# A change to a kernel

A Trainium2 kernel in Tile for eight cores. Each change is traced through the code before it is run; then its result is given, and at the end why.

## The inputs

From the reference program:

~~~python
kernel_name = 'mk_macaron_d1_jaxref_r8_27e66d'
~~~

The reference program's inputs, by name, type and shape, before any split over the cores:

~~~text
L0_attn_x: bfloat16 [8, 256, 256]
L0_attn_w_q: bfloat16 [256, 256]
L0_attn_w_k: bfloat16 [256, 256]
L0_attn_w_v: bfloat16 [256, 256]
L0_attn_w_o: bfloat16 [256, 256]
L0_attn_gate: bfloat16 [1]
L0_attn_memories: bfloat16 [4, 256, 256]
L0_attn_memory_norms: bfloat16 [4, 256]
L0_ffn_w_gate: bfloat16 [256, 64]
L0_ffn_w_shared_up: bfloat16 [256, 128]
L0_ffn_w_shared_down: bfloat16 [64, 256]
L0_ffn_w_up: bfloat16 [64, 256, 64]
L0_ffn_w_down: bfloat16 [64, 32, 256]
~~~

## The kernel

This version passes the check below.

~~~python
import concourse.tile as tile
from concourse import bass, mybir
from concourse.kernels.custom_comms.mesh import tile_mesh_allgather_device
BF = mybir.dt.bfloat16
F32 = mybir.dt.float32
ACT = mybir.ActivationFunctionType
OP = mybir.AluOpType
AX = mybir.AxisListType
GROUPS = [list(range(8))]
def input_shard_spec():
    return {"L0_attn_x": (("core_a", "core_b", "hbm"), None, None)}
class K:
    def __init__(self, tc, ins, outs):
        self.tc, self.nc, self.outs = tc, tc.nc, outs
        self.ins = {k: v[tuple(slice(None) for _ in v.shape)] for k, v in ins.items()}
    def ps(self, shape, dtype=F32, name="ps"):
        return self.psum.tile(shape, dtype, name=name, tag="ps")
    def mm(self, out, lhsT, rhs, start, stop=True):
        return self.nc.tensor.matmul(out, lhsT, rhs, start=start, stop=stop, skip_group_check=True)
    def loads(self):
        nc, ins = self.nc, self.ins
        W = self.wp
        self.x0 = W.tile([128, 2, 256], BF, name="x0")
        xs = ins["L0_attn_x"].flatten_outer_dims().rearrange("(t p) c -> p t c", p=128)
        nc.sync.dma_start(out=self.x0[:, 0, :], in_=xs[:, 0, :])
        nc.scalar.dma_start(out=self.x0[:, 1, :], in_=xs[:, 1, :])
        self.wg = W.tile([128, 2, 64], BF, name="wg")
        nc.scalar.dma_start(out=self.wg[:], in_=ins["L0_ffn_w_gate"].rearrange("(p j) e -> p j e", j=2))
        self.wut, self.wu, self.wd = [], [], []
        for q in range(8):
            t = W.tile([128, 8, 2, 64], BF, name=f"wu{q}")
            src = ins["L0_ffn_w_up"][8 * q:8 * q + 8].rearrange("e (p j) h -> p e j h", j=2)
            nc.sync.dma_start(out=t[:], in_=src)
            self.wut.append(t)
            self.wu.append(W.tile([128, 2, 2, 8, 32], BF, name=f"wr{q}"))
        self.wsu = W.tile([128, 2, 128], BF, name="wsu")
        nc.scalar.dma_start(out=self.wsu[:], in_=ins["L0_ffn_w_shared_up"].rearrange("(p j) e -> p j e", j=2))
        self.wsd = W.tile([128, 256], BF, name="wsd")
        nc.gpsimd.memset(self.wsd[64:128, :], 0.0)
        nc.scalar.dma_start(out=self.wsd[0:64, :], in_=ins["L0_ffn_w_shared_down"])
        self.gate = W.tile([128, 1], BF, name="gate")
        nc.scalar.dma_start(out=self.gate[:], in_=ins["L0_attn_gate"].unsqueeze(0).to_broadcast([128, 1]))
        self.nrm = W.tile([4, 256], BF, name="nrm")
        nc.scalar.dma_start(out=self.nrm[:], in_=ins["L0_attn_memory_norms"])
        for q in range(4):
            t = W.tile([128, 4, 256], BF, name=f"wd{q}")
            src = ins["L0_ffn_w_down"][16 * q:16 * q + 16].flatten_outer_dims().rearrange("(k p) c -> p k c", p=128)
            nc.sync.dma_start(out=t[:], in_=src)
            self.wd.append(t)
        self.wn = {}
        for n in ("w_q", "w_k", "w_v", "w_o"):
            t = W.tile([128, 2, 256], BF, name="n" + n)
            nc.sync.dma_start(out=t[:], in_=ins["L0_attn_" + n].rearrange("(t p) c -> p t c", p=128))
            self.wn[n] = t
        self.mem = W.tile([128, 4, 2, 256], BF, name="mem")
        nc.sync.dma_start(out=self.mem[:], in_=ins["L0_attn_memories"].rearrange("m (t p) e -> p m t e", p=128))
    def relay(self, q):
        for j in range(2):
            self.nc.vector.tensor_copy(out=self.wu[q][:, j], in_=self.wut[q][:, :, j, :].rearrange("p e (v h) -> p v e h", v=2))
    def consts(self):
        nc, C = self.nc, self.cp
        g = nc.gpsimd
        U32 = mybir.dt.uint32
        self.junk = C.tile([128, 512], BF, name="junk")
        nc.vector.memset(self.junk[:], 0.5)
        self.eps = C.tile([128, 1], F32, name="eps")
        nc.vector.memset(self.eps[:], 1e-5)
        one = C.tile([128, 128], F32, name="one")
        g.memset(one[:], 1.0)
        self.ones32 = one
        self.id32 = C.tile([128, 128], F32, name="id32")
        g.affine_select(out=self.id32[:], in_=one[:], pattern=[[-1, 128]], compare_op=OP.is_equal, fill=0.0, base=0, channel_multiplier=1)
        tri = C.tile([8, 8], BF, name="tri")
        g.affine_select(out=tri[:], in_=one[0:8, 0:8], pattern=[[1, 8]], compare_op=OP.is_gt, fill=0.0, base=0, channel_multiplier=-1)
        self.id = C.tile([128, 128], BF, name="idb")
        g.tensor_copy(out=self.id[:], in_=self.id32[:])
        self.um = C.tile([128, 257], BF, name="um")
        g.memset(self.um[:, 128:257], 1.0)
        g.affine_select(out=self.um[:, 0:128], in_=one[:], pattern=[[1, 128]], compare_op=OP.is_gt, fill=0.0, base=0, channel_multiplier=-1)
        self.onesb = self.um[:, 256:257]
        pid = nc.vector.partition_id()
        self.ind = C.tile([8, 1], BF, name="ind")
        nc.vector.tensor_copy(out=self.ind[:], in_=tri[:, bass.ds(pid, 1)])
        self.wm = C.tile([128, 256], BF, name="wm")
        g.memset(self.wm[64:128, :], 0.0)
        self.hs = C.tile([128, 256], BF, name="hs")
        g.memset(self.hs[64:128, :], 0.0)
        self.sel = C.tile([128, 16, 4, 32], BF, name="sel")
        g.tensor_copy(out=self.sel[:].rearrange("p k a b -> p (k a) b"), in_=self.id[:, 0:64].unsqueeze(2).to_broadcast([128, 64, 32]))
        NEG = -1.0e9
        zero = C.tile([128, 128], BF, name="zero")
        g.memset(zero[:], 0.0)
        self.mqk = C.tile([128, 128], BF, name="mqk")
        self.mkq = C.tile([128, 128], BF, name="mkq")
        g.affine_select(out=self.mqk[:], in_=zero[:], pattern=[[-1, 128]], compare_op=OP.is_ge, fill=NEG, base=0, channel_multiplier=1)
        g.affine_select(out=self.mkq[:], in_=zero[:], pattern=[[1, 128]], compare_op=OP.is_ge, fill=NEG, base=0, channel_multiplier=-1)
        self.aug = C.tile([128, 1], F32, name="aug")
        a4 = C.tile([128, 4], F32, name="a4")
        g.affine_select(out=a4[:], in_=one[:, 0:4], pattern=[[-32, 4]], compare_op=OP.is_equal, fill=0.0, base=-16, channel_multiplier=1)
        nc.vector.tensor_reduce(out=self.aug[:], in_=a4[:], axis=AX.X, op=OP.add)
        self.wqp = C.tile([128, 2, 16, 32], BF, name="wqp")
        g.memset(self.wqp[:].bitcast(U32), 0)
        self.wkp = C.tile([128, 2, 16, 32], BF, name="wkp")
        g.memset(self.wkp[:].bitcast(U32), 0)
        self.negm = C.tile([128, 3, 4, 4, 32], BF, name="negm")
        g.memset(self.negm[:].bitcast(U32), 0)
        self.vaug = C.tile([128, 2, 16, 17], BF, name="vaug")
        g.memset(self.vaug[:, :, :, 16], 1.0)
    def warm(self, n):
        p = self.ps([128, 512], name="wu")
        for k in range(n):
            self.mm(p[:], self.junk[:, 0:128], self.junk[:], start=(k == 0))
    def attn_weights(self):
        nc, C = self.nc, self.cp
        self.wqT = C.tile([128, 2, 256], BF, name="wqT")
        self.wvT = C.tile([128, 2, 256], BF, name="wvT")
        self.woT = C.tile([128, 2, 256], BF, name="woT")
        for n in ("w_q", "w_k", "w_v", "w_o"):
            src = self.wn[n]
            p = self.ps([128, 2, 256], BF, name="wT")
            for j in range(2):
                for t in range(2):
                    blk = src[:, t, j::2] if n != "w_o" else src[:, t, j * 128:(j + 1) * 128]
                    nc.tensor.transpose(p[:, j, t * 128:(t + 1) * 128], blk, self.id[:])
            if n == "w_q":
                nc.scalar.copy(out=self.wqT[:], in_=p[:])
                nc.gpsimd.tensor_scalar_mul(out=self.wqp[:, :, :, 0:16], in0=self.wqT[:].rearrange("p j (h d) -> p j h d", d=16), scalar1=0.25)
            elif n == "w_k":
                nc.scalar.copy(out=self.wkp[:, :, :, 0:16], in_=p[:].rearrange("p j (h d) -> p j h d", d=16))
            elif n == "w_v":
                nc.scalar.copy(out=self.wvT[:], in_=p[:])
            else:
                nc.scalar.copy(out=self.woT[:], in_=p[:])
        self.nT = C.tile([128, 2, 4], BF, name="nT")
        p = self.ps([128, 2, 4], BF, name="pn")
        for t in range(2):
            nc.tensor.transpose(p[:, t, :], self.nrm[:, t * 128:(t + 1) * 128], self.id[0:4, 0:4])
        nc.vector.tensor_copy(out=self.nT[:], in_=p[:])
    def gates(self):
        nc, C = self.nc, self.cp
        self.g = C.tile([128, 2], F32, name="g")
        nc.scalar.activation(out=self.g[:, 0:1], in_=self.gate[:], func=ACT.Exp, scale=-1.0)
        nc.scalar.activation(out=self.g[:, 1:2], in_=self.gate[:], func=ACT.Exp, scale=1.0)
        nc.vector.tensor_scalar_add(out=self.g[:], in0=self.g[:], scalar1=1.0)
        nc.vector.reciprocal(out=self.g[:], in_=self.g[:])
    def norm(self, x, tag, want32):
        nc, S = self.nc, self.sp
        dt = F32 if want32 else BF
        ident = self.id32 if want32 else self.id
        xn = S.tile([128, 2, 256], dt, name="xn" + tag)
        st = S.tile([128, 2, 6], F32, name="st")
        mv = S.tile([128, 2, 2], F32, name="mv")
        rs = S.tile([128, 2], F32, name="rs")
        xT = S.tile([128, 2, 256], BF, name="xT" + tag)
        xT32 = S.tile([128, 2, 256], F32, name="xT32") if want32 else None
        for t in range(2):
            nc.vector.bn_stats(out=st[:, t, :], in_=x[:, t, :])
            nc.vector.bn_aggr(out=mv[:, t, :], in_=st[:, t, :])
            nc.scalar.activation(out=rs[:, t:t + 1], in_=mv[:, t, 1:2], func=ACT.Ln, bias=self.eps[:])
            nc.scalar.activation(out=rs[:, t:t + 1], in_=rs[:, t:t + 1], func=ACT.Exp, scale=-0.5)
            nc.vector.tensor_scalar(out=xn[:, t, :], in0=x[:, t, :], scalar1=mv[:, t, 0:1], scalar2=rs[:, t:t + 1], op0=OP.subtract, op1=OP.mult)
            p = self.ps([128, 2, 128], dt, name="xTp")
            for j in range(2):
                nc.tensor.transpose(p[:, j, :], xn[:, t, j::2], ident[:])
            nc.scalar.copy(out=xT[:, :, t * 128:(t + 1) * 128], in_=p[:])
            if want32:
                nc.vector.tensor_copy(out=xT32[:, :, t * 128:(t + 1) * 128], in_=p[:])
        return xT, xT32
    def route(self, xT32, li):
        nc, S = self.nc, self.sp
        lg = self.ps([128, 2, 64], name="lg")
        for t in range(2):
            for j in range(2):
                self.mm(lg[:, t, :], xT32[:, j, t * 128:(t + 1) * 128], self.wg32[:, j, :], start=(t == 0 and j == 0))
        s = S.tile([128, 2, 64], F32, name="s")
        nc.scalar.activation(out=s[:], in_=lg[:], func=ACT.Exp, scale=-1.0)
        nc.scalar.preload_act_table_set("silu_and_others")
        nc.vector.tensor_scalar_add(out=s[:], in0=s[:], scalar1=1.0)
        nc.vector.reciprocal(out=s[:], in_=s[:])
        top = S.tile([128, 2, 8], F32, name="top")
        mask = S.tile([128, 2, 64], BF, name="mask")
        ws = S.tile([128, 2, 64], F32, name="ws")
        den = S.tile([128, 2], F32, name="den")
        w = S.tile([128, 2, 64], BF, name="w")
        for t in range(2):
            nc.vector.max(out=top[:, t, :], in_=s[:, t, :])
        for t in range(2):
            nc.vector.tensor_scalar(out=mask[:, t, :], in0=s[:, t, :], scalar1=top[:, t, 5:6], scalar2=None, op0=OP.is_ge)
        cp = self.ps([1, 64], name="cp")
        for t in range(2):
            self.mm(cp[:], self.onesb, mask[:, t, :], start=(t == 0))
        cnt = S.tile([1, 64], BF, name=f"cnt{li}")
        nc.vector.tensor_copy(out=cnt[:], in_=cp[:])
        allc = S.tile([8, 64], BF, name=f"allc{li}")
        tile_mesh_allgather_device(self.tc, allc[:], cnt[:], "R p f -> S (R p) f", replica_groups=GROUPS)
        for t in range(2):
            nc.vector.scalar_tensor_tensor(out=ws[:, t, :], in0=s[:, t, :], scalar=top[:, t, 5:6], in1=s[:, t, :], op0=OP.is_ge, op1=OP.mult, accum_out=den[:, t:t + 1])
        nc.vector.reciprocal(out=den[:], in_=den[:])
        for t in range(2):
            nc.vector.tensor_scalar_mul(out=w[:, t, :], in0=ws[:, t, :], scalar1=den[:, t:t + 1])
        pos = self.ps([64, 256], name="pos")
        self.mm(pos[:, 0:256], mask[:, 0, :], self.um[:, 0:256], start=True)
        self.mm(pos[:, 128:256], mask[:, 1, :], self.um[:, 0:128], start=False)
        wT = self.ps([64, 256], name="wT")
        for t in range(2):
            self.mm(wT[:, t * 128:(t + 1) * 128], w[:, t, :], self.id[:], start=(t == 0))
        wTs = S.tile([64, 256], F32, name="wTs")
        nc.vector.tensor_copy(out=wTs[:], in_=wT[:])
        poss = S.tile([64, 256], F32, name="poss")
        nc.scalar.copy(out=poss[:], in_=pos[:])
        return allc, wTs, poss
    def up(self, kk, xT):
        nc, S = self.nc, self.sp
        gp = self.ps([128, 2, 256], name="gp")
        vp = self.ps([128, 2, 256], name="vp")
        wu = self.wu[kk]
        for dst, gv in ((gp, 0), (vp, 1)):
            for m in range(2):
                for j in range(2):
                    self.mm(dst[:, m, :], wu[:, j, gv, 4 * m:4 * m + 4, :].rearrange("p a b -> p (a b)"), xT[:, j, :], start=(m == 0 and j == 0))
        sg = S.tile([128, 2, 256], BF, name="sg", bufs=3)
        nc.scalar.activation(out=sg[:], in_=gp[:], func=ACT.Silu)
        hk = S.tile([128, 2, 256], BF, name=f"h{kk}")
        nc.vector.tensor_mul(out=hk[:], in0=sg[:], in1=vp[:])
        return hk
    def ffn(self, x, li, out_dt, tail):
        nc, S = self.nc, self.sp
        xT, xT32 = self.norm(x, "f", True)
        if li == 0:
            self.relay(0)
        h = [self.up(0, xT)]
        allc, wTs, poss = self.route(xT32, li)
        for kk in range(1, 8):
            if li == 0:
                self.relay(kk)
            h.append(self.up(kk, xT))
        sh = self.ps([64, 2, 256], name="sh")
        for hlf in range(2):
            for j in range(2):
                self.mm(sh[:, hlf, :], self.wsu[:, j, hlf * 64:(hlf + 1) * 64], xT[:, j, :], start=(hlf == 0 and j == 0))
        sgs = S.tile([64, 256], BF, name="sgs")
        nc.scalar.activation(out=sgs[:], in_=sh[:, 1, :], func=ACT.Silu)
        nc.scalar.preload_act_table_set("natural_log_exp_and_others")
        nc.vector.tensor_mul(out=self.hs[0:64, :], in0=sgs[:], in1=sh[:, 0, :])
        bp = self.ps([64, 1], name="bp")
        self.mm(bp[:], allc[:], self.ind[:], start=True)
        thr = S.tile([64, 1], F32, name="thr")
        nc.vector.tensor_scalar(out=thr[:], in0=bp[:], scalar1=-1.0, scalar2=128.0, op0=OP.mult, op1=OP.add)
        wm = self.wm
        nc.vector.scalar_tensor_tensor(out=wm[0:64, :], in0=poss[:], scalar=thr[:], in1=wTs[:], op0=OP.is_lt, op1=OP.mult)
        acc = [self.ps([128, 256], name=f"acc{t}") for t in range(2)]
        for t in range(2):
            self.mm(acc[t][:], self.hs[:, t * 128:(t + 1) * 128], self.wsd[:], start=True, stop=False)
        for kk in range(8):
            wb = self.ps([128, 2, 256], name="wb")
            for m in range(2):
                self.mm(wb[:, m, :], self.sel[:, 2 * kk + m].rearrange("e a b -> e (a b)"), wm[:], start=(m == 0))
            nc.vector.tensor_mul(out=h[kk][:], in0=h[kk][:], in1=wb[:])
        SPLIT = 5
        def down(kk, t):
            for m in range(2):
                k = 2 * kk + m
                self.mm(acc[t][:], h[kk][:, m, t * 128:(t + 1) * 128], self.wd[k // 4][:, k % 4, :], start=False, stop=(k == 15))
        for kk in range(SPLIT):
            for t in range(2):
                down(kk, t)
        y = S.tile([128, 2, 256], out_dt, name=f"y{li}")
        for t in range(2):
            for kk in range(SPLIT, 8):
                down(kk, t)
            nc.vector.scalar_tensor_tensor(out=y[:, t, :], in0=acc[t][:], scalar=0.5, in1=x[:, t, :], op0=OP.mult, op1=OP.add)
            if tail is not None:
                tail(y, t)
        return y
    def attention(self, x1):
        nc, S = self.nc, self.sp
        xT, _ = self.norm(x1, "a", False)
        qp = S.tile([128, 4, 256], BF, name="qp")
        kp = S.tile([128, 4, 256], BF, name="kp")
        for ii in range(2):
            for dst, w in ((qp, self.wqp), (kp, self.wkp)):
                p = self.ps([128, 2, 256], name="qkp")
                for m in range(2):
                    i = 2 * ii + m
                    for j in range(2):
                        self.mm(p[:, m, :], w[:, j, 4 * i:4 * i + 4, :].rearrange("p a b -> p (a b)"), xT[:, j, :], start=(m == 0 and j == 0))
                if dst is qp:
                    nc.scalar.copy(out=dst[:, 2 * ii:2 * ii + 2, :], in_=p[:])
                else:
                    nc.vector.tensor_scalar_add(out=dst[:, 2 * ii:2 * ii + 2, :], in0=p[:], scalar1=self.aug[:])
        qa = [None] * 4
        pr = [[None] * 4 for _ in range(4)]
        loc = S.tile([128, 2, 16, 16], BF, name="loc")
        def scores(i, lhs, rhs, m):
            ps = []
            for j in range(4):
                p = self.ps([128, 3, 128], name="sc")
                self.mm(p[:, 0::2, :], self.id[:], m[:].unsqueeze(1).to_broadcast([128, 2, 128]), start=True, stop=False)
                ps.append(p)
            return ps
        def maxes(i):
            ps = scores(i, qp, kp, self.mqk)
            for b in range(2):
                for j in range(4):
                    r = slice(32 * j, 32 * j + 32)
                    if b == 0:
                        self.mm(ps[j][:, 1:3, :], qp[r, i, 128:256], kp[r, i, :], start=False, stop=False)
                    else:
                        self.mm(ps[j][:, 0, :], qp[r, i, 0:128], kp[r, i, 0:128], start=False)
            for j in range(4):
                nc.vector.tensor_reduce(out=self.negm[:, :, i, j, 16], in_=ps[j][:], axis=AX.X, op=OP.max, negate=True)
            nc.vector.tensor_tensor(out=self.negm[:, 1, i, :, 16], in0=self.negm[:, 1, i, :, 16], in1=self.negm[:, 2, i, :, 16], op=OP.min)
            p = self.ps([128, 256], name="qa")
            for j in range(2):
                self.mm(p[:], self.wqp[:, j, 4 * i:4 * i + 4, :].rearrange("p a b -> p (a b)"), xT[:, j, :], start=(j == 0), stop=False)
            for t in range(2):
                self.mm(p[:, t * 128:(t + 1) * 128], self.negm[:, t, i].rearrange("p a b -> p (a b)"), self.id[:], start=False)
            qa[i] = S.tile([128, 256], BF, name=f"qa{i}")
            nc.scalar.copy(out=qa[i][:], in_=p[:])
        def probs(i):
            ps = scores(i, kp, qa[i], self.mkq)
            for b in range(2):
                for j in range(4):
                    r = slice(32 * j, 32 * j + 32)
                    if b == 0:
                        self.mm(ps[j][:, 0:2, :], kp[r, i, 0:128], qa[i][r, :], start=False, stop=False)
                    else:
                        self.mm(ps[j][:, 2, :], kp[r, i, 128:256], qa[i][r, 128:256], start=False)
            for j in range(4):
                pr[i][j] = S.tile([128, 3, 128], BF, name=f"p{i}{j}")
                nc.scalar.activation(out=pr[i][j][:], in_=ps[j][:], func=ACT.Exp)
        def values(i):
            av = self.ps([128, 2, 4, 17], name="av")
            first = True
            for t in range(2):
                for j in range(4):
                    h = 4 * i + j
                    for kt in range(t + 1):
                        self.mm(av[:, t, j, :], pr[i][j][:, t + kt, :], self.vaug[:, kt, h, :], start=first, stop=(kt == t))
                        first = False
            rs = S.tile([128, 2, 4], F32, name="rsum", bufs=2)
            nc.vector.reciprocal(out=rs[:], in_=av[:, :, :, 16])
            nc.vector.tensor_mul(out=loc[:, :, 4 * i:4 * i + 4, :], in0=av[:, :, :, 0:16], in1=rs[:].unsqueeze(3).to_broadcast([128, 2, 4, 16]))
        maxes(0)
        vp = self.ps([128, 2, 256], name="vpp")
        for t in range(2):
            for j in range(2):
                self.mm(vp[:, t, :], xT[:, j, t * 128:(t + 1) * 128], self.wvT[:, j, :], start=(t == 0 and j == 0))
        nc.scalar.activation(out=self.vaug[:, :, :, 0:16], in_=vp[:].rearrange("p t (h d) -> p t h d", d=16), func=ACT.Copy, scale=self.g[:, 1:2])
        qf = self.ps([128, 2, 256], name="qf")
        for m in range(2):
            for j in range(2):
                self.mm(qf[:, m, :], self.wqT[:, j, m * 128:(m + 1) * 128], xT[:, j, :], start=(m == 0 and j == 0))
        sig = S.tile([128, 2, 256], BF, name="sig")
        em = S.tile([128, 2, 256], F32, name="em")
        nc.scalar.activation(out=em[:], in_=qf[:], func=ACT.Exp)
        nc.gpsimd.tensor_scalar_min(out=em[:], in0=em[:], scalar1=1.0)
        maxes(1)
        nc.vector.scalar_tensor_tensor(out=sig[:], in0=qf[:], scalar=0.0, in1=em[:], op0=OP.max, op1=OP.add)
        probs(0)
        rp = self.ps([128, 2, 4], name="rp")
        for t in range(2):
            for d in range(2):
                self.mm(rp[:, t, :], sig[:, d, t * 128:(t + 1) * 128], self.nT[:, d, :], start=(t == 0 and d == 0))
        raw = S.tile([128, 2, 4], F32, name="raw")
        nc.scalar.copy(out=raw[:], in_=rp[:])
        rl = self.ps([128, 4], name="rl")
        for t in range(2):
            self.mm(rl[:], self.ones32[:], raw[:, t, :], start=(t == 0))
        mx = S.tile([128, 1], F32, name="mx")
        nc.vector.tensor_reduce(out=mx[:], in_=rl[:], axis=AX.X, op=OP.max, negate=True)
        nc.vector.tensor_scalar_mul(out=mx[:], in0=mx[:], scalar1=1.0 / 256)
        we = S.tile([128, 4], F32, name="we")
        wsum = S.tile([128, 1], F32, name="wsum")
        nc.scalar.activation(out=we[:], in_=rl[:], func=ACT.Exp, bias=mx[:], scale=1.0 / 256, accum_out=wsum[:])
        nc.vector.reciprocal(out=wsum[:], in_=wsum[:])
        nc.vector.tensor_scalar(out=we[:], in0=we[:], scalar1=wsum[:], scalar2=self.g[:, 0:1], op0=OP.mult, op1=OP.mult)
        nc.vector.tensor_scalar_max(out=raw[:], in0=raw[:], scalar1=1e-6)
        nc.vector.reciprocal(out=raw[:], in_=raw[:])
        coef = S.tile([128, 2, 4], BF, name="coef")
        nc.vector.tensor_mul(out=coef[:], in0=raw[:], in1=we[:].unsqueeze(1).to_broadcast([128, 2, 4]))
        maxes(2)
        cb = S.tile([128, 4, 256], BF, name="cb")
        for mm2 in range(2):
            cpn = self.ps([128, 2, 256], name="cpn")
            for m in range(2):
                for t in range(2):
                    self.mm(cpn[:, m, t * 128:(t + 1) * 128], coef[:, t, 2 * mm2 + m:2 * mm2 + m + 1].to_broadcast([128, 128]), self.id[:], start=(m == 0 and t == 0))
            nc.scalar.copy(out=cb[:, 2 * mm2:2 * mm2 + 2, :], in_=cpn[:])
        sgc = S.tile([128, 2, 4, 256], BF, name="sgc")
        for d in range(2):
            nc.gpsimd.tensor_mul(out=sgc[:, d], in0=cb[:], in1=sig[:, d:d + 1, :].to_broadcast([128, 4, 256]))
        probs(1)
        values(0)
        maxes(3)
        probs(2)
        values(1)
        comb = self.ps([128, 2, 256], name="comb")
        for dt in range(2):
            for m in range(4):
                for d in range(2):
                    self.mm(comb[:, dt, :], self.mem[:, m, d, dt * 128:(dt + 1) * 128], sgc[:, d, m, :], start=(dt == 0 and m == 0 and d == 0), stop=False)
        def locT(dt):
            for t in range(2):
                self.mm(comb[:, dt, t * 128:(t + 1) * 128], loc[:, t, 8 * dt:8 * dt + 8, :].rearrange("p a b -> p (a b)"), self.id[:], start=False)
        locT(0)
        probs(3)
        values(2)
        values(3)
        locT(1)
        cT = S.tile([128, 2, 256], BF, name="cT")
        x2 = S.tile([128, 2, 256], F32, name="x2")
        nc.scalar.copy(out=cT[:, :, 0:128], in_=comb[:, :, 0:128])
        nc.vector.tensor_copy(out=cT[:, :, 128:256], in_=comb[:, :, 128:256])
        for t in range(2):
            op = self.ps([128, 256], name="op")
            for dt in range(2):
                self.mm(op[:], cT[:, dt, t * 128:(t + 1) * 128], self.woT[:, dt, :], start=(dt == 0))
            nc.vector.tensor_add(out=x2[:, t, :], in0=op[:], in1=x1[:, t, :])
        return x2
    def tail(self, y, t):
        nc = self.nc
        every = self.sp.tile([128, 8, 256], BF, name=f"every{t}")
        tile_mesh_allgather_device(self.tc, every[:], y[:, t, :], "R p f -> S p R f", replica_groups=GROUPS)
        out = self.outs[0][:, :, :].rearrange("r (t p) c -> p r t c", p=128)
        for q in range(2):
            eng = nc.sync if q == 0 else nc.scalar
            eng.dma_start(out=out[:, 4 * q:4 * q + 4, t, :], in_=every[:, 4 * q:4 * q + 4, :])
    def run(self):
        tc, nc = self.tc, self.nc
        with tc.sbuf_pool(name="w", bufs=1) as self.wp, tc.sbuf_pool(name="c", bufs=1) as self.cp, \
                tc.sbuf_pool(name="s", bufs=1) as self.sp, \
                tc.psum_pool(name="ps", bufs=8) as self.psum:
            nc.scalar.preload_act_table_set("natural_log_exp_and_others")
            self.loads()
            self.consts()
            self.warm(8)
            self.wg32 = self.cp.tile([128, 2, 64], F32, name="wg32")
            nc.vector.tensor_copy(out=self.wg32[:], in_=self.wg[:])
            self.gates()
            x1 = self.ffn(self.x0, 0, F32, None)
            self.attn_weights()
            x2 = self.attention(x1)
            self.ffn(x2, 1, BF, self.tail)
def kernel(tc, ins, outs):
    K(tc, ins, outs).run()
~~~

## The check

Each version is built for the chip and then run in the instruction-level simulator with its race detector on. The run must end, and the outputs must be finite and agree with the reference within bounds. A version can fail by a data race, a semaphore race, a deadlock, NaN or inf, wrong values, a read of memory that it has not written, or a refusal by the build. The simulator fills memory that was never written with NaN and refuses most reads of bytes that still belong to an earlier tile. Tile gives a tile its slot at its first write; tiles of one tag take their slots in the order in which the code first writes them, while other ready work may be reordered; a deadlock over slots is found when the kernel is built. The race detector takes semaphore waits and drains, with what follows from them, as order. Queue order serves between TensorE's matmuls and transposes, except in the row-tile case below; on another engine it does not order a compute instruction's write after an earlier compute instruction's read, whatever the distance. It also counts as data races, when nothing orders them, two engines on one PSUM bank and 32-partition quadrant, reads included; two matmuls from different row tiles of one tiling mode into one bank and quadrant; and two Pool instructions in which different Q7 cores both read or both write the same 16 partitions, the cores being counted from each operand's start partition. A wait on an engine's compute instruction covers its earlier compute instructions. Most reads of SBUF or PSUM bytes last written under another tensor's name are refused, padding included.

## Change 1, to the kernel above

~~~diff
--- before.py
+++ after.py
@@ -24,28 +24,32 @@
         xs = ins["L0_attn_x"].flatten_outer_dims().rearrange("(t p) c -> p t c", p=128)
         nc.sync.dma_start(out=self.x0[:, 0, :], in_=xs[:, 0, :])
         nc.scalar.dma_start(out=self.x0[:, 1, :], in_=xs[:, 1, :])
-        self.wg = W.tile([128, 2, 64], BF, name="wg")
-        nc.scalar.dma_start(out=self.wg[:], in_=ins["L0_ffn_w_gate"].rearrange("(p j) e -> p j e", j=2))
         self.wut, self.wu, self.wd = [], [], []
+        up = ins["L0_ffn_w_up"].rearrange("(a e) (p j) h -> a p e (j h)", a=2, j=4)
         for q in range(8):
-            t = W.tile([128, 8, 2, 64], BF, name=f"wu{q}")
-            src = ins["L0_ffn_w_up"][8 * q:8 * q + 8].rearrange("e (p j) h -> p e j h", j=2)
-            nc.sync.dma_start(out=t[:], in_=src)
+            t = W.tile([128, 4, 4, 64], BF, name=f"wu{q}")
+            for a in range(2):
+                nc.sync.dma_start(out=t[64 * a:64 * a + 64].rearrange("p e j h -> p e (j h)"), in_=up[a, :, 4 * q:4 * q + 4, :])
             self.wut.append(t)
-            self.wu.append(W.tile([128, 2, 2, 8, 32], BF, name=f"wr{q}"))
-        self.wsu = W.tile([128, 2, 128], BF, name="wsu")
-        nc.scalar.dma_start(out=self.wsu[:], in_=ins["L0_ffn_w_shared_up"].rearrange("(p j) e -> p j e", j=2))
-        self.wsd = W.tile([128, 256], BF, name="wsd")
-        nc.gpsimd.memset(self.wsd[64:128, :], 0.0)
-        nc.scalar.dma_start(out=self.wsd[0:64, :], in_=ins["L0_ffn_w_shared_down"])
-        self.gate = W.tile([128, 1], BF, name="gate")
-        nc.scalar.dma_start(out=self.gate[:], in_=ins["L0_attn_gate"].unsqueeze(0).to_broadcast([128, 1]))
-        self.nrm = W.tile([4, 256], BF, name="nrm")
-        nc.scalar.dma_start(out=self.nrm[:], in_=ins["L0_attn_memory_norms"])
+            self.wu.append(W.tile([128, 4, 2, 4, 32], BF, name=f"wr{q}"))
+            if q == 0:
+                self.wg = W.tile([128, 2, 64], BF, name="wg")
+                nc.sync.dma_start(out=self.wg[:], in_=ins["L0_ffn_w_gate"].rearrange("(p j) e -> p j e", j=2))
+            if q == 3:
+                self.gate = W.tile([128, 1], BF, name="gate")
+                nc.sync.dma_start(out=self.gate[:], in_=ins["L0_attn_gate"].unsqueeze(0).to_broadcast([128, 1]))
+                self.nrm = W.tile([4, 256], BF, name="nrm")
+                nc.sync.dma_start(out=self.nrm[:], in_=ins["L0_attn_memory_norms"])
+                self.wsu = W.tile([64, 4, 128], BF, name="wsu")
+                nc.sync.dma_start(out=self.wsu[:], in_=ins["L0_ffn_w_shared_up"].rearrange("(p j) e -> p j e", j=4))
+                self.wsd = W.tile([128, 256], BF, name="wsd")
+                nc.vector.memset(self.wsd[64:128, :], 0.0)
+                nc.sync.dma_start(out=self.wsd[0:64, :], in_=ins["L0_ffn_w_shared_down"])
+        down = ins["L0_ffn_w_down"].rearrange("(a q e) h c -> a (e h) q c", a=2, e=4)
         for q in range(4):
-            t = W.tile([128, 4, 256], BF, name=f"wd{q}")
-            src = ins["L0_ffn_w_down"][16 * q:16 * q + 16].flatten_outer_dims().rearrange("(k p) c -> p k c", p=128)
-            nc.sync.dma_start(out=t[:], in_=src)
+            t = W.tile([128, 2, 2, 256], BF, name=f"wd{q}")
+            for a in range(2):
+                nc.sync.dma_start(out=t[:, a], in_=down[a, :, 2 * q:2 * q + 2, :])
             self.wd.append(t)
         self.wn = {}
         for n in ("w_q", "w_k", "w_v", "w_o"):
@@ -55,16 +59,20 @@
         self.mem = W.tile([128, 4, 2, 256], BF, name="mem")
         nc.sync.dma_start(out=self.mem[:], in_=ins["L0_attn_memories"].rearrange("m (t p) e -> p m t e", p=128))
     def relay(self, q):
-        for j in range(2):
-            self.nc.vector.tensor_copy(out=self.wu[q][:, j], in_=self.wut[q][:, :, j, :].rearrange("p e (v h) -> p v e h", v=2))
+        eng = self.nc.vector if q % 2 == 0 else self.nc.gpsimd
+        for v in range(2):
+            eng.tensor_copy(out=self.wu[q][:, :, v], in_=self.wut[q][:, :, :, 32 * v:32 * v + 32].rearrange("p e j h -> p j e h"))
     def consts(self):
         nc, C = self.nc, self.cp
         g = nc.gpsimd
         U32 = mybir.dt.uint32
         self.junk = C.tile([128, 512], BF, name="junk")
-        nc.vector.memset(self.junk[:], 0.5)
+        nc.vector.memset(self.junk[:].bitcast(U32), 0x3C003C00)
+        self.pid = nc.vector.partition_id()
         self.eps = C.tile([128, 1], F32, name="eps")
         nc.vector.memset(self.eps[:], 1e-5)
+        self.neg1 = C.tile([128, 1], F32, name="neg1")
+        nc.vector.memset(self.neg1[:], -1.0)
         one = C.tile([128, 128], F32, name="one")
         g.memset(one[:], 1.0)
         self.ones32 = one
@@ -78,15 +86,21 @@
         g.memset(self.um[:, 128:257], 1.0)
         g.affine_select(out=self.um[:, 0:128], in_=one[:], pattern=[[1, 128]], compare_op=OP.is_gt, fill=0.0, base=0, channel_multiplier=-1)
         self.onesb = self.um[:, 256:257]
-        pid = nc.vector.partition_id()
+        self.tri = tri
+    def consts2(self):
+        nc, C = self.nc, self.cp
+        g = nc.gpsimd
+        U32 = mybir.dt.uint32
+        one = self.ones32
         self.ind = C.tile([8, 1], BF, name="ind")
-        nc.vector.tensor_copy(out=self.ind[:], in_=tri[:, bass.ds(pid, 1)])
+        nc.vector.tensor_copy(out=self.ind[:], in_=self.tri[:, bass.ds(self.pid, 1)])
         self.wm = C.tile([128, 256], BF, name="wm")
         g.memset(self.wm[64:128, :], 0.0)
         self.hs = C.tile([128, 256], BF, name="hs")
         g.memset(self.hs[64:128, :], 0.0)
-        self.sel = C.tile([128, 16, 4, 32], BF, name="sel")
-        g.tensor_copy(out=self.sel[:].rearrange("p k a b -> p (k a) b"), in_=self.id[:, 0:64].unsqueeze(2).to_broadcast([128, 64, 32]))
+        self.sel = C.tile([128, 8, 2, 4, 32], BF, name="sel")
+        for hlf in range(2):
+            g.tensor_copy(out=self.sel[:, :, hlf], in_=self.id[:, 32 * hlf:32 * hlf + 32].rearrange("p (q a) -> p q a", a=4).unsqueeze(3).to_broadcast([128, 8, 4, 32]))
         NEG = -1.0e9
         zero = C.tile([128, 128], BF, name="zero")
         g.memset(zero[:], 0.0)
@@ -97,7 +111,7 @@
         self.aug = C.tile([128, 1], F32, name="aug")
         a4 = C.tile([128, 4], F32, name="a4")
         g.affine_select(out=a4[:], in_=one[:, 0:4], pattern=[[-32, 4]], compare_op=OP.is_equal, fill=0.0, base=-16, channel_multiplier=1)
-        nc.vector.tensor_reduce(out=self.aug[:], in_=a4[:], axis=AX.X, op=OP.add)
+        self.a4 = a4
         self.wqp = C.tile([128, 2, 16, 32], BF, name="wqp")
         g.memset(self.wqp[:].bitcast(U32), 0)
         self.wkp = C.tile([128, 2, 16, 32], BF, name="wkp")
@@ -106,6 +120,7 @@
         g.memset(self.negm[:].bitcast(U32), 0)
         self.vaug = C.tile([128, 2, 16, 17], BF, name="vaug")
         g.memset(self.vaug[:, :, :, 16], 1.0)
+        nc.vector.tensor_reduce(out=self.aug[:], in_=a4[:], axis=AX.X, op=OP.add)
     def warm(self, n):
         p = self.ps([128, 512], name="wu")
         for k in range(n):
@@ -124,7 +139,7 @@
                     nc.tensor.transpose(p[:, j, t * 128:(t + 1) * 128], blk, self.id[:])
             if n == "w_q":
                 nc.scalar.copy(out=self.wqT[:], in_=p[:])
-                nc.gpsimd.tensor_scalar_mul(out=self.wqp[:, :, :, 0:16], in0=self.wqT[:].rearrange("p j (h d) -> p j h d", d=16), scalar1=0.25)
+                nc.vector.tensor_scalar_mul(out=self.wqp[:, :, :, 0:16], in0=self.wqT[:].rearrange("p j (h d) -> p j h d", d=16), scalar1=0.25)
             elif n == "w_k":
                 nc.scalar.copy(out=self.wkp[:, :, :, 0:16], in_=p[:].rearrange("p j (h d) -> p j h d", d=16))
             elif n == "w_v":
@@ -143,31 +158,84 @@
         nc.scalar.activation(out=self.g[:, 1:2], in_=self.gate[:], func=ACT.Exp, scale=1.0)
         nc.vector.tensor_scalar_add(out=self.g[:], in0=self.g[:], scalar1=1.0)
         nc.vector.reciprocal(out=self.g[:], in_=self.g[:])
-    def norm(self, x, tag, want32):
+    def stats(self, x):
         nc, S = self.nc, self.sp
-        dt = F32 if want32 else BF
-        ident = self.id32 if want32 else self.id
-        xn = S.tile([128, 2, 256], dt, name="xn" + tag)
         st = S.tile([128, 2, 6], F32, name="st")
         mv = S.tile([128, 2, 2], F32, name="mv")
         rs = S.tile([128, 2], F32, name="rs")
-        xT = S.tile([128, 2, 256], BF, name="xT" + tag)
-        xT32 = S.tile([128, 2, 256], F32, name="xT32") if want32 else None
         for t in range(2):
             nc.vector.bn_stats(out=st[:, t, :], in_=x[:, t, :])
             nc.vector.bn_aggr(out=mv[:, t, :], in_=st[:, t, :])
             nc.scalar.activation(out=rs[:, t:t + 1], in_=mv[:, t, 1:2], func=ACT.Ln, bias=self.eps[:])
             nc.scalar.activation(out=rs[:, t:t + 1], in_=rs[:, t:t + 1], func=ACT.Exp, scale=-0.5)
-            nc.vector.tensor_scalar(out=xn[:, t, :], in0=x[:, t, :], scalar1=mv[:, t, 0:1], scalar2=rs[:, t:t + 1], op0=OP.subtract, op1=OP.mult)
-            p = self.ps([128, 2, 128], dt, name="xTp")
+        return mv, rs
+    def xhat(self, out, x, mv, rs, t):
+        self.nc.vector.tensor_scalar(out=out, in0=x[:, t, :], scalar1=mv[:, t, 0:1], scalar2=rs[:, t:t + 1], op0=OP.subtract, op1=OP.mult)
+    def norm_ffn(self, x):
+        nc, S = self.nc, self.sp
+        mv, rs = self.stats(x)
+        xnb = S.tile([128, 2, 2, 256], BF, name="xnb")
+        xn32 = S.tile([128, 2, 256], F32, name="xn32")
+        xT = S.tile([128, 4, 256], BF, name="xT")
+        xT32 = S.tile([128, 2, 256], F32, name="xT32")
+        pb = []
+        for t in range(2):
+            self.xhat(xnb[:, t, 0], x, mv, rs, t)
+            nc.vector.tensor_copy(out=xnb[:, t, 1], in_=xnb[:, t, 0])
+            p = self.ps([128, 4, 128], BF, name="xTp")
+            for j in range(4):
+                nc.tensor.transpose(p[:, j, :], xnb[:, t].rearrange("p a c -> p (a c)")[:, j::4], self.id[:])
+            pb.append(p)
+        for t in range(2):
+            ts = slice(t * 128, (t + 1) * 128)
+            nc.scalar.copy(out=xT[:, 0:2, ts], in_=pb[t][:, 0:2])
+            nc.vector.tensor_copy(out=xT[:, 2:4, ts], in_=pb[t][:, 2:4])
+        p = self.ps([128, 2, 2, 128], F32, name="xTp32")
+        for t in range(2):
+            self.xhat(xn32[:, t], x, mv, rs, t)
             for j in range(2):
-                nc.tensor.transpose(p[:, j, :], xn[:, t, j::2], ident[:])
+                nc.tensor.transpose(p[:, t, j, :], xn32[:, t, j::2], self.id32[:])
+            nc.vector.tensor_copy(out=xT32[:, :, t * 128:(t + 1) * 128], in_=p[:, t])
+        return xT, xT32
+    def norm_attn(self, x):
+        nc, S = self.nc, self.sp
+        mv, rs = self.stats(x)
+        xn = S.tile([128, 2, 256], BF, name="xna")
+        xT = S.tile([128, 2, 256], BF, name="xTa")
+        for t in range(2):
+            self.xhat(xn[:, t], x, mv, rs, t)
+            p = self.ps([128, 2, 128], BF, name="xTp")
+            for j in range(2):
+                nc.tensor.transpose(p[:, j, :], xn[:, t, j::2], self.id[:])
             nc.scalar.copy(out=xT[:, :, t * 128:(t + 1) * 128], in_=p[:])
-            if want32:
-                nc.vector.tensor_copy(out=xT32[:, :, t * 128:(t + 1) * 128], in_=p[:])
-        return xT, xT32
-    def route(self, xT32, li):
+        return xT
+    def ffn(self, x, li, out_dt, tail, mid=None):
         nc, S = self.nc, self.sp
+        first = li == 0
+        xT, xT32 = self.norm_ffn(x)
+        banks = {}
+        h = [S.tile([128, 2, 256], BF, name=f"h{kk}") for kk in range(8)]
+        def up(kk):
+            gp = self.ps([128, 2, 256], name="gp")
+            vp = self.ps([128, 2, 256], name="vp")
+            wu = self.wu[kk]
+            for half in range(2):
+                for j in range(4):
+                    for a in range(2):
+                        dst, gv = ((gp, 0), (vp, 1))[a if half == 0 else 1 - a]
+                        r = slice(64 * a, 64 * a + 64)
+                        self.mm(dst[:, a, :], wu[r, j, gv].rearrange("p e h -> p (e h)"), xT[r, j, :], start=(half == 0 and j == 0), stop=(j == 3))
+            banks[kk] = (gp, vp)
+        def silu(kk):
+            sg = S.tile([128, 2, 256], BF, name="sg", bufs=3)
+            nc.scalar.activation(out=sg[:], in_=banks[kk][0][:], func=ACT.Silu)
+            nc.vector.tensor_mul(out=h[kk][:], in0=sg[:], in1=banks[kk][1][:])
+        if first:
+            self.relay(0)
+            self.relay(1)
+        up(0)
+        if first:
+            nc.vector.tensor_copy(out=self.wg32[:], in_=self.wg[:])
         lg = self.ps([128, 2, 64], name="lg")
         for t in range(2):
             for j in range(2):
@@ -175,6 +243,10 @@
         s = S.tile([128, 2, 64], F32, name="s")
         nc.scalar.activation(out=s[:], in_=lg[:], func=ACT.Exp, scale=-1.0)
         nc.scalar.preload_act_table_set("silu_and_others")
+        if first:
+            self.relay(2)
+            self.relay(3)
+        up(1)
         nc.vector.tensor_scalar_add(out=s[:], in0=s[:], scalar1=1.0)
         nc.vector.reciprocal(out=s[:], in_=s[:])
         top = S.tile([128, 2, 8], F32, name="top")
@@ -186,6 +258,12 @@
             nc.vector.max(out=top[:, t, :], in_=s[:, t, :])
         for t in range(2):
             nc.vector.tensor_scalar(out=mask[:, t, :], in0=s[:, t, :], scalar1=top[:, t, 5:6], scalar2=None, op0=OP.is_ge)
+        up(2)
+        silu(0)
+        if first:
+            self.relay(4)
+            self.relay(5)
+            self.relay(7)
         cp = self.ps([1, 64], name="cp")
         for t in range(2):
             self.mm(cp[:], self.onesb, mask[:, t, :], start=(t == 0))
@@ -193,77 +271,69 @@
         nc.vector.tensor_copy(out=cnt[:], in_=cp[:])
         allc = S.tile([8, 64], BF, name=f"allc{li}")
         tile_mesh_allgather_device(self.tc, allc[:], cnt[:], "R p f -> S (R p) f", replica_groups=GROUPS)
+        silu(1)
         for t in range(2):
             nc.vector.scalar_tensor_tensor(out=ws[:, t, :], in0=s[:, t, :], scalar=top[:, t, 5:6], in1=s[:, t, :], op0=OP.is_ge, op1=OP.mult, accum_out=den[:, t:t + 1])
         nc.vector.reciprocal(out=den[:], in_=den[:])
         for t in range(2):
             nc.vector.tensor_scalar_mul(out=w[:, t, :], in0=ws[:, t, :], scalar1=den[:, t:t + 1])
+        up(3)
+        if first:
+            self.relay(6)
+        silu(2)
         pos = self.ps([64, 256], name="pos")
         self.mm(pos[:, 0:256], mask[:, 0, :], self.um[:, 0:256], start=True)
         self.mm(pos[:, 128:256], mask[:, 1, :], self.um[:, 0:128], start=False)
         wT = self.ps([64, 256], name="wT")
         for t in range(2):
             self.mm(wT[:, t * 128:(t + 1) * 128], w[:, t, :], self.id[:], start=(t == 0))
+        poss = S.tile([64, 256], F32, name="poss")
+        nc.scalar.copy(out=poss[:], in_=pos[:])
         wTs = S.tile([64, 256], F32, name="wTs")
         nc.vector.tensor_copy(out=wTs[:], in_=wT[:])
-        poss = S.tile([64, 256], F32, name="poss")
-        nc.scalar.copy(out=poss[:], in_=pos[:])
-        return allc, wTs, poss
-    def up(self, kk, xT):
-        nc, S = self.nc, self.sp
-        gp = self.ps([128, 2, 256], name="gp")
-        vp = self.ps([128, 2, 256], name="vp")
-        wu = self.wu[kk]
-        for dst, gv in ((gp, 0), (vp, 1)):
-            for m in range(2):
-                for j in range(2):
-                    self.mm(dst[:, m, :], wu[:, j, gv, 4 * m:4 * m + 4, :].rearrange("p a b -> p (a b)"), xT[:, j, :], start=(m == 0 and j == 0))
-        sg = S.tile([128, 2, 256], BF, name="sg", bufs=3)
-        nc.scalar.activation(out=sg[:], in_=gp[:], func=ACT.Silu)
-        hk = S.tile([128, 2, 256], BF, name=f"h{kk}")
-        nc.vector.tensor_mul(out=hk[:], in0=sg[:], in1=vp[:])
-        return hk
-    def ffn(self, x, li, out_dt, tail):
-        nc, S = self.nc, self.sp
-        xT, xT32 = self.norm(x, "f", True)
-        if li == 0:
-            self.relay(0)
-        h = [self.up(0, xT)]
-        allc, wTs, poss = self.route(xT32, li)
-        for kk in range(1, 8):
-            if li == 0:
-                self.relay(kk)
-            h.append(self.up(kk, xT))
+        silu(3)
+        if first:
+            self.consts2()
+        for kk in range(4, 8):
+            up(kk)
+            silu(kk)
         sh = self.ps([64, 2, 256], name="sh")
         for hlf in range(2):
-            for j in range(2):
-                self.mm(sh[:, hlf, :], self.wsu[:, j, hlf * 64:(hlf + 1) * 64], xT[:, j, :], start=(hlf == 0 and j == 0))
-        sgs = S.tile([64, 256], BF, name="sgs")
-        nc.scalar.activation(out=sgs[:], in_=sh[:, 1, :], func=ACT.Silu)
-        nc.scalar.preload_act_table_set("natural_log_exp_and_others")
-        nc.vector.tensor_mul(out=self.hs[0:64, :], in0=sgs[:], in1=sh[:, 0, :])
+            for j in range(4):
+                self.mm(sh[:, hlf, :], self.wsu[:, j, hlf * 64:(hlf + 1) * 64], xT[0:64, j, :], start=(hlf == 0 and j == 0))
         bp = self.ps([64, 1], name="bp")
         self.mm(bp[:], allc[:], self.ind[:], start=True)
         thr = S.tile([64, 1], F32, name="thr")
         nc.vector.tensor_scalar(out=thr[:], in0=bp[:], scalar1=-1.0, scalar2=128.0, op0=OP.mult, op1=OP.add)
         wm = self.wm
         nc.vector.scalar_tensor_tensor(out=wm[0:64, :], in0=poss[:], scalar=thr[:], in1=wTs[:], op0=OP.is_lt, op1=OP.mult)
+        sgs = S.tile([64, 256], BF, name="sgs")
+        nc.scalar.activation(out=sgs[:], in_=sh[:, 1, :], func=ACT.Silu)
+        nc.scalar.preload_act_table_set("natural_log_exp_and_others")
+        nc.vector.tensor_mul(out=self.hs[0:64, :], in0=sgs[:], in1=sh[:, 0, :])
         acc = [self.ps([128, 256], name=f"acc{t}") for t in range(2)]
-        for t in range(2):
-            self.mm(acc[t][:], self.hs[:, t * 128:(t + 1) * 128], self.wsd[:], start=True, stop=False)
-        for kk in range(8):
+        def sel(kk):
             wb = self.ps([128, 2, 256], name="wb")
             for m in range(2):
-                self.mm(wb[:, m, :], self.sel[:, 2 * kk + m].rearrange("e a b -> e (a b)"), wm[:], start=(m == 0))
+                self.mm(wb[:, m, :], self.sel[:, kk, m].rearrange("e a b -> e (a b)"), wm[:], start=(m == 0))
             nc.vector.tensor_mul(out=h[kk][:], in0=h[kk][:], in1=wb[:])
-        SPLIT = 5
         def down(kk, t):
             for m in range(2):
-                k = 2 * kk + m
-                self.mm(acc[t][:], h[kk][:, m, t * 128:(t + 1) * 128], self.wd[k // 4][:, k % 4, :], start=False, stop=(k == 15))
+                self.mm(acc[t][:], h[kk][:, m, t * 128:(t + 1) * 128], self.wd[kk // 2][:, m, kk % 2, :], start=False, stop=(kk == 7 and m == 1))
+        AHEAD, SPLIT = 3, 4
+        for kk in range(AHEAD):
+            sel(kk)
+        for t in range(2):
+            self.mm(acc[t][:], self.hs[:, t * 128:(t + 1) * 128], self.wsd[:], start=True, stop=False)
         for kk in range(SPLIT):
+            if kk + AHEAD < 8:
+                sel(kk + AHEAD)
             for t in range(2):
                 down(kk, t)
+        for kk in range(SPLIT + AHEAD, 8):
+            sel(kk)
+        if mid is not None:
+            mid()
         y = S.tile([128, 2, 256], out_dt, name=f"y{li}")
         for t in range(2):
             for kk in range(SPLIT, 8):
@@ -274,7 +344,7 @@
         return y
     def attention(self, x1):
         nc, S = self.nc, self.sp
-        xT, _ = self.norm(x1, "a", False)
+        xT = self.norm_attn(x1)
         qp = S.tile([128, 4, 256], BF, name="qp")
         kp = S.tile([128, 4, 256], BF, name="kp")
         for ii in range(2):
@@ -310,6 +380,7 @@
             for j in range(4):
                 nc.vector.tensor_reduce(out=self.negm[:, :, i, j, 16], in_=ps[j][:], axis=AX.X, op=OP.max, negate=True)
             nc.vector.tensor_tensor(out=self.negm[:, 1, i, :, 16], in0=self.negm[:, 1, i, :, 16], in1=self.negm[:, 2, i, :, 16], op=OP.min)
+        def fold(i):
             p = self.ps([128, 256], name="qa")
             for j in range(2):
                 self.mm(p[:], self.wqp[:, j, 4 * i:4 * i + 4, :].rearrange("p a b -> p (a b)"), xT[:, j, :], start=(j == 0), stop=False)
@@ -341,45 +412,54 @@
             rs = S.tile([128, 2, 4], F32, name="rsum", bufs=2)
             nc.vector.reciprocal(out=rs[:], in_=av[:, :, :, 16])
             nc.vector.tensor_mul(out=loc[:, :, 4 * i:4 * i + 4, :], in0=av[:, :, :, 0:16], in1=rs[:].unsqueeze(3).to_broadcast([128, 2, 4, 16]))
+        def V():
+            vp = self.ps([128, 2, 256], name="vpp")
+            for t in range(2):
+                for j in range(2):
+                    self.mm(vp[:, t, :], xT[:, j, t * 128:(t + 1) * 128], self.wvT[:, j, :], start=(t == 0 and j == 0))
+            nc.scalar.activation(out=self.vaug[:, :, :, 0:16], in_=vp[:].rearrange("p t (h d) -> p t h d", d=16), func=ACT.Copy, scale=self.g[:, 1:2])
         maxes(0)
-        vp = self.ps([128, 2, 256], name="vpp")
-        for t in range(2):
-            for j in range(2):
-                self.mm(vp[:, t, :], xT[:, j, t * 128:(t + 1) * 128], self.wvT[:, j, :], start=(t == 0 and j == 0))
-        nc.scalar.activation(out=self.vaug[:, :, :, 0:16], in_=vp[:].rearrange("p t (h d) -> p t h d", d=16), func=ACT.Copy, scale=self.g[:, 1:2])
+        maxes(1)
+        V()
         qf = self.ps([128, 2, 256], name="qf")
         for m in range(2):
             for j in range(2):
-                self.mm(qf[:, m, :], self.wqT[:, j, m * 128:(m + 1) * 128], xT[:, j, :], start=(m == 0 and j == 0))
+                self.mm(qf[:, m, :], self.wqT[:, j, m * 128:(m + 1) * 128], xT[:, j, :], start=(m == 0 and j == 0), stop=False)
+        self.mm(qf[:], self.um[:, 129:257], self.junk[:], start=False)
         sig = S.tile([128, 2, 256], BF, name="sig")
         em = S.tile([128, 2, 256], F32, name="em")
-        nc.scalar.activation(out=em[:], in_=qf[:], func=ACT.Exp)
-        nc.gpsimd.tensor_scalar_min(out=em[:], in0=em[:], scalar1=1.0)
-        maxes(1)
-        nc.vector.scalar_tensor_tensor(out=sig[:], in0=qf[:], scalar=0.0, in1=em[:], op0=OP.max, op1=OP.add)
+        nc.scalar.activation(out=em[:], in_=qf[:], func=ACT.Exp, bias=self.neg1[:])
+        nc.vector.scalar_tensor_tensor(out=sig[:], in0=em[:], scalar=1.0, in1=qf[:], op0=OP.min, op1=OP.max)
+        fold(0)
+        maxes(2)
         probs(0)
+        fold(1)
         rp = self.ps([128, 2, 4], name="rp")
         for t in range(2):
             for d in range(2):
                 self.mm(rp[:, t, :], sig[:, d, t * 128:(t + 1) * 128], self.nT[:, d, :], start=(t == 0 and d == 0))
         raw = S.tile([128, 2, 4], F32, name="raw")
-        nc.scalar.copy(out=raw[:], in_=rp[:])
+        nc.vector.tensor_copy(out=raw[:], in_=rp[:])
         rl = self.ps([128, 4], name="rl")
         for t in range(2):
             self.mm(rl[:], self.ones32[:], raw[:, t, :], start=(t == 0))
+        rec = S.tile([128, 2, 4], F32, name="rec")
+        nc.vector.tensor_scalar_max(out=rec[:], in0=raw[:], scalar1=1e-6)
+        nc.vector.reciprocal(out=rec[:], in_=rec[:])
         mx = S.tile([128, 1], F32, name="mx")
         nc.vector.tensor_reduce(out=mx[:], in_=rl[:], axis=AX.X, op=OP.max, negate=True)
         nc.vector.tensor_scalar_mul(out=mx[:], in0=mx[:], scalar1=1.0 / 256)
         we = S.tile([128, 4], F32, name="we")
         wsum = S.tile([128, 1], F32, name="wsum")
         nc.scalar.activation(out=we[:], in_=rl[:], func=ACT.Exp, bias=mx[:], scale=1.0 / 256, accum_out=wsum[:])
+        maxes(3)
+        probs(1)
         nc.vector.reciprocal(out=wsum[:], in_=wsum[:])
         nc.vector.tensor_scalar(out=we[:], in0=we[:], scalar1=wsum[:], scalar2=self.g[:, 0:1], op0=OP.mult, op1=OP.mult)
-        nc.vector.tensor_scalar_max(out=raw[:], in0=raw[:], scalar1=1e-6)
-        nc.vector.reciprocal(out=raw[:], in_=raw[:])
         coef = S.tile([128, 2, 4], BF, name="coef")
-        nc.vector.tensor_mul(out=coef[:], in0=raw[:], in1=we[:].unsqueeze(1).to_broadcast([128, 2, 4]))
-        maxes(2)
+        nc.vector.tensor_mul(out=coef[:], in0=rec[:], in1=we[:].unsqueeze(1).to_broadcast([128, 2, 4]))
+        fold(2)
+        values(0)
         cb = S.tile([128, 4, 256], BF, name="cb")
         for mm2 in range(2):
             cpn = self.ps([128, 2, 256], name="cpn")
@@ -389,12 +469,12 @@
             nc.scalar.copy(out=cb[:, 2 * mm2:2 * mm2 + 2, :], in_=cpn[:])
         sgc = S.tile([128, 2, 4, 256], BF, name="sgc")
         for d in range(2):
-            nc.gpsimd.tensor_mul(out=sgc[:, d], in0=cb[:], in1=sig[:, d:d + 1, :].to_broadcast([128, 4, 256]))
-        probs(1)
-        values(0)
-        maxes(3)
+            eng = nc.gpsimd if d == 0 else nc.vector
+            eng.tensor_mul(out=sgc[:, d], in0=cb[:], in1=sig[:, d:d + 1, :].to_broadcast([128, 4, 256]))
         probs(2)
+        fold(3)
         values(1)
+        probs(3)
         comb = self.ps([128, 2, 256], name="comb")
         for dt in range(2):
             for m in range(4):
@@ -404,7 +484,6 @@
             for t in range(2):
                 self.mm(comb[:, dt, t * 128:(t + 1) * 128], loc[:, t, 8 * dt:8 * dt + 8, :].rearrange("p a b -> p (a b)"), self.id[:], start=False)
         locT(0)
-        probs(3)
         values(2)
         values(3)
         locT(1)
@@ -426,21 +505,25 @@
         for q in range(2):
             eng = nc.sync if q == 0 else nc.scalar
             eng.dma_start(out=out[:, 4 * q:4 * q + 4, t, :], in_=every[:, 4 * q:4 * q + 4, :])
+    def body(self):
+        nc = self.nc
+        nc.scalar.preload_act_table_set("natural_log_exp_and_others")
+        self.loads()
+        self.consts()
+        self.warm(8)
+        self.wg32 = self.cp.tile([128, 2, 64], F32, name="wg32")
+        def mid():
+            self.gates()
+            self.attn_weights()
+        x1 = self.ffn(self.x0, 0, F32, None, mid)
+        x2 = self.attention(x1)
+        self.ffn(x2, 1, BF, self.tail)
     def run(self):
         tc, nc = self.tc, self.nc
         with tc.sbuf_pool(name="w", bufs=1) as self.wp, tc.sbuf_pool(name="c", bufs=1) as self.cp, \
                 tc.sbuf_pool(name="s", bufs=1) as self.sp, \
                 tc.psum_pool(name="ps", bufs=8) as self.psum:
-            nc.scalar.preload_act_table_set("natural_log_exp_and_others")
-            self.loads()
-            self.consts()
-            self.warm(8)
-            self.wg32 = self.cp.tile([128, 2, 64], F32, name="wg32")
-            nc.vector.tensor_copy(out=self.wg32[:], in_=self.wg[:])
-            self.gates()
-            x1 = self.ffn(self.x0, 0, F32, None)
-            self.attn_weights()
-            x2 = self.attention(x1)
-            self.ffn(x2, 1, BF, self.tail)
+            with tc.manual_schedule():
+                self.body()
 def kernel(tc, ins, outs):
     K(tc, ins, outs).run()
~~~

### Trace

1. Hunks in order.
 - loads: `wu{q}` becomes [128,4,4,64], filled by two 64-partition DMAs; `wr{q}` becomes [128,4,2,4,32]; `wsu` [64,4,128]; `wd{q}` [128,2,2,256]; small loads move to sync; the `wsd` memset moves to Vector.
 - relay: alternates Vector and Pool, one copy per v.
 - consts: `junk` is set by a U32 pattern, `neg1` is new, `pid` moves, and the rest goes to `consts2`.
 - attn_weights: the `wqp` scaling moves from Pool to Vector.
 - norm: split into `stats`, `xhat`, `norm_ffn` and `norm_attn`; `xT` is [128,4,256] with 64 channels duplicated over two partition halves.
 - ffn: `up` uses K=64 slices `r`, banks gp and vp; `silu` is separate; `sel` runs ahead by 3; `mid` is called before the last downs.
 - attention: `fold` is split from `maxes`; a ones-times-junk matmul goes into `qf`; `sig` has a new formula; `rec` is new; the order of blocks changes.
 - run: `manual_schedule` around `body`.

2. Weight layout. `up = ...rearrange("(a e) (p j) h -> a p e (j h)", a=2, j=4)` puts expert 32a+4q+e, channel 4p+j, at partition 64a+p. Both halves, partitions 0-63 and 64-127, are written for each q, so all of `wut` has a writer. j has step 64 and h step 1, so (j h) merges. `relay` writes v=0 and v=1, all of `wu[q]`, reading `[:, :, :, 32v:32v+32]`. Relays run 0,1 before up(0); 2,3 before up(1); 4,5,7 after up(2); 6 after up(3), so each precedes its `up`. Closed.

3. Is `xT` matched to it? `xnb[:, t]` flattened is 512 columns, and `[:, j::4]` picks 128. Column 4p+j for p<64 is channel 4p+j; p=64..127 repeats the copy in `xnb[:, t, 1]`. So partition 64a+p holds channel 4p+j, as the weights do. ScalarE writes j 0-1 and VectorE j 2-3 of `xT`, from one PSUM tile `pb[t]`: two engines read one bank, which the PSUM page calls a collision unless ordered. The language of Tile states that a same-bank pair of two engines within a tensor is serialized, so it is ordered. Closed.

4. Expert order through the tail. h[kk][:, m] holds experts 32m+4kk+0..3 on partitions 32e+h. `sel[:, kk, m]` takes identity columns 32m+4kk+a, which matches. `down` is indexed "(a q e) h c -> a (e h) q c" with q=kk, found as `wd[kk // 2][:, m, kk % 2]`, since `wd[q]` takes 2q and 2q+1. For kk=7: wd[3][:, m, 1]. Matches. The shared branch uses `xT[0:64, j]` against `wsu` [64,4,128]: 4·64 channels, complete.

5. The matmul groups of `up`. For half 0: j=0,a=0 writes gp[:,0,:] from rows 0-63 with start; j=0,a=1 writes vp[:,1,:] from rows 64-127 with start; and so on to j=3. For half 1: j=0,a=0 writes vp[:,0,:] from rows 0-63, start False; j=0,a=1 writes gp[:,1,:] from rows 64-127. Numerically, the half-0 start clears the whole 2 KiB bank's bits, so the half-1 first matmul overwrites its own 256 columns and then accumulates. The values would be right if the order held.

6. Does the order hold? A tile [128,2,256] F32 is 2 KiB, exactly one bank. K=64 operands starting at partitions 0 and 64 are two row tiles of one tiling mode. At the seam, the half-0 matmul j=3,a=1 writes bank vp from row tile 64, and the next instruction, half-1 j=0,a=0, writes bank vp from row tile 0, over all four quadrants. The same occurs for gp: half-0 j=3,a=0 (row tile 0) and half-1 j=0,a=1 (row tile 64), with two instructions between. The Trainium skill, PSUM, states that different row tiles cannot access one PSUM bank at the same time and that software must synchronize them; such pairs raise the collision error. The alternation `a if half == 0 else 1 - a` separates the two tiles inside a half, but not across the seam.

7. Does anything order that pair? No other engine instruction sits between them in `up`, and the tile's first reader, `silu`, comes only after both halves, so no wait through another engine exists. Tile gives two TensorE instructions queue order only, and the check does not accept that across row tiles. The two regions are disjoint columns of one tile. In `maxes` and `probs`, by contrast, each row tile j has its own `ps[j]`. The suspicion stands: a race in up(0), and again in every later `up`.

8. PSUM slots under program order, for a build-time deadlock. Up to up(2): gp0, vp0, lg, gp1, vp1, gp2, vp2, with lg released by its Exp issued before up(1): at most 7. After silu(0): gp1, vp1, gp2, vp2, cp. At up(3): gp2, vp2, gp3, vp3, and then silu(2), pos and wT, which fit. In the tail two acc, sh, bp and up to four wb, each released by its `tensor_mul`; `mid` allocates one tile at a time with its copy following. In attention, `maxes(0)` and `maxes(1)` need four each with reduces behind them; qf ends at `sig` before `maxes(2)`; rl ends at `we` before `maxes(3)`. No cycle found.

9. New operands. `0x3C003C00` has 22 significant bits after removing eight zero bits, so an fp32 immediate carries it exactly; bf16 0x3C00 is 2^-7, and 128 rows times 2^-7 times ones gives 1. Then qf is q+1, `bias=neg1` restores exp(q), and max(min(exp q,1), q+1) equals max(q,0)+min(exp q,1), since exp q ≥ q+1. `um[:, 129:257]` is 128 columns written as ones. The Vector op has only one PSUM input, qf.

10. Others. `consts2` runs before the first reads of `ind`, `wm`, `hs` and `sel` in the tail of the first ffn. `wg32` is written before lg. `wsd` rows 64-127 come from the Vector memset, 0-63 from DMA. Pool touches no PSUM. `raw` is no longer overwritten in place, since `rec` holds the reciprocal. The tile context's `manual_schedule` internals are not printed; the verdict does not rest on them.

11. Weighing. Layout, values, slots and first writes all close. What remains is the seam of `up`, two row tiles writing one bank with queue order alone, and it is independent of data and schedule. The forecast is a data race on the gp and vp banks, first met in up(0).

Verdict before the run: it fails with a data race (chance of passing: 12 in 100).

### Result

The version failed with a data race.

~~~text
concourse.bass_interp.WorkerRaceCondition: Worker process crashed during simulation: 1 (exit code 1), 2 (exit code 1), 3 (exit code 1), 4 (exit code 1), 5 (exit code 1), 6 (exit code 1), 7 (exit code 1), 8 (exit code 1)
Worker 1 raised bass_rust.PsumBankConflict: PSUM bank conflict (core 0): PE WRITE(vp_261) and the earlier PE WRITE(vp_261) both use PSUM bank 3, partitions 0-31, and nothing orders them: the earlier instruction is PE instruction #52 and engine PE is only synchronized with PE instructions through #36. PSUM collision: two Tensor Engine matmuls from different row tiles (stationary operands at SBUF partitions 64 and 0, tiling mode 64x128) write the same PSUM bank quadrant (partitions 0-127 and 0-127) without ordering. The PE array runs different row tiles of one tiling mode concurrently; on trn2 t [cut]
Prior Instruction I-269 :  PE Matmult out=[dt.float32@vp_261_set+256:[[512, 128], [1, 256]]] in=[dt.bfloat16@xT_219_set+66304:[[1024, 64], [1, 256]], dt.bfloat16@wr0_115_set+66432:[[1024, 64], [1, 128]]] start_tensor_calc=False stop_tensor_calc=True tile_size=(64, 128) tile_position=(64, 0) ldweights=False  layer=timed_kernel
Current Instruction I-270 :  PE Matmult out=[dt.float32@vp_261_set:[[512, 128], [1, 256]]] in=[dt.bfloat16@xT_219_set:[[1024, 64], [1, 256]], dt.bfloat16@wr0_115_set+128:[[1024, 64], [1, 128]]] start_tensor_calc=False stop_tensor_calc=False tile_size=(64, 128) tile_position=(0, 0) ldweights=False  layer=timed_kernel
Prior Instruction Traceback:
File "kernel.py", line 529, in kernel
K(tc, ins, outs).run()
File "kernel.py", line 527, in run
self.body()
File "kernel.py", line 518, in body
x1 = self.ffn(self.x0, 0, F32, None, mid)
File "kernel.py", line 236, in ffn
up(0)
~~~

## Trying a fix

Step 6 found this seam: I-269 is half 0's last matmul (tile_position 64), I-270 half 1's first (0), both writing vp_261. The repair must keep row tiles off shared banks, so each a gets its own bank, with gate and value as its column halves.

~~~diff
--- before.py
+++ after.py
@@ -217,18 +217,17 @@
         h = [S.tile([128, 2, 256], BF, name=f"h{kk}") for kk in range(8)]
         def up(kk):
-            gp = self.ps([128, 2, 256], name="gp")
-            vp = self.ps([128, 2, 256], name="vp")
+            pa = [self.ps([128, 2, 256], name=f"up{a}") for a in range(2)]
             wu = self.wu[kk]
             for half in range(2):
                 for j in range(4):
                     for a in range(2):
-                        dst, gv = ((gp, 0), (vp, 1))[a if half == 0 else 1 - a]
                         r = slice(64 * a, 64 * a + 64)
-                        self.mm(dst[:, a, :], wu[r, j, gv].rearrange("p e h -> p (e h)"), xT[r, j, :], start=(half == 0 and j == 0), stop=(j == 3))
-            banks[kk] = (gp, vp)
+                        self.mm(pa[a][:, half, :], wu[r, j, half].rearrange("p e h -> p (e h)"), xT[r, j, :], start=(half == 0 and j == 0), stop=(j == 3))
+            banks[kk] = pa
         def silu(kk):
             sg = S.tile([128, 2, 256], BF, name="sg", bufs=3)
-            nc.scalar.activation(out=sg[:], in_=banks[kk][0][:], func=ACT.Silu)
-            nc.vector.tensor_mul(out=h[kk][:], in0=sg[:], in1=banks[kk][1][:])
+            for a in range(2):
+                nc.scalar.activation(out=sg[:, a], in_=banks[kk][a][:, 0], func=ACT.Silu)
+                nc.vector.tensor_mul(out=h[kk][:, a], in0=sg[:, a], in1=banks[kk][a][:, 1])
         if first:
             self.relay(0)
~~~

Row tile 0 now writes only one bank of each pair and row tile 64 only the other. The start at half 0 clears each bank once, and half 1 overwrites its clear columns. The bank count stays at two per `up`, and `sg` orders the ScalarE read before the VectorE read. The code after `up(0)` has not run yet, so a hidden fault in the new schedule or Pool work is the main risk. Chance of passing: 77 in 100.

The patched version passed the check.

The run confirms that `up` and `silu` pass the check with one bank per row tile; it was not run on a chip. The patch cures the fault: the two row tiles still alternate, with no wait added. The try's "must keep row tiles off shared banks" is stricter than the rule, which forbids only unordered writes; a real wait between the two row tiles' writes would also satisfy it. Each `silu` call now issues two activations and two multiplies. The forecast's "The code after `up(0)` has not run yet" goes too far: the message places only TensorE there, and other engines may have been ahead. `maxes` and `probs` need no mending.

## Why change 1 failed

The deciding rule is in the check and on the Trainium skill's PSUM page: different row tiles of one tiling mode may not write one bank and quadrant unordered, and queue order does not serve, even for disjoint columns. A chip would be at risk too: the page measured error 1004 at four or more fp32 columns per matmul, and these write 256. Before the change, `up` used all 128 rows and so had no row tiles.

The trace in hindsight. The trace's forecast was right, and steps 6 and 7 decided it. The `gp` seam, with two instructions between, is a further pair of the same kind that the message does not name.

Step 1 is loose in two places. Each `j` of `xT` holds 64 channels, so over its four `j` all 256 channels are duplicated. Not all the rest of `consts` goes to `consts2`: `eps`, `one`, `id32`, `tri`, `id` and `um` are still made in `consts`.

Step 9 is loose in its count: "22 significant bits after removing eight zero bits". Removing eight zero bits does leave 22 bits, but the lowest two of those are zeros as well. 0x3C003C00 has its top bit at 29 and its lowest at 10, so 20 significant bits and ten trailing zeros; fp32 still holds it exactly.

The patched version leaves slots, layout and the `sig` formula of this change as they stand, apart from `up` and `silu`, so its pass settles those doubts for the simulator.

To carry over. When matmuls use different row tiles, such as K=64 slices at partitions 0 and 64, list which row tile writes each PSUM bank and quadrant over the whole loop, seams between halves included. Give each row tile its own bank, or order their writes with a wait; alternating banks within a half does not order the seam.
